# A change to a kernel

A Trainium2 kernel in Tile. Each change is traced through the code before it is run; then its result is given, and at the end why.

## The inputs

The reference program's inputs, by name, type and shape:

~~~text
L0_attn_x: float32 [4, 1024, 256]
L0_attn_wq: float32 [256, 256]
L0_attn_bq: float32 [256]
L0_attn_wk: float32 [256, 256]
L0_attn_bk: float32 [256]
L0_attn_wv: float32 [256, 256]
L0_attn_bv: float32 [256]
L0_attn_wo: float32 [256, 256]
L0_attn_bo: float32 [256]
L0_ffn_wqkv: float32 [2, 256, 1536]
L0_ffn_q_scale: float32 [2, 64]
L0_ffn_k_scale: float32 [2, 64]
L0_ffn_wo: float32 [2, 512, 256]
L0_ffn_ln_g: float32 [2, 256]
L0_ffn_ln_b: float32 [2, 256]
L0_ffn_w1: float32 [2, 256, 1364]
L0_ffn_b1: float32 [2, 1364]
L0_ffn_w2: float32 [2, 682, 256]
L0_ffn_b2: float32 [2, 256]
~~~

## The kernel

This version passes the check below. Parts that the changes do not touch are left out, as marked.

~~~python
from contextlib import ExitStack
import numpy as np
import concourse.bass as bass
import concourse.tile as tile
from concourse import mybir
from concourse._compat import with_exitstack
from concourse.masks import make_identity
F32 = mybir.dt.float32
AF = mybir.ActivationFunctionType
ALU = mybir.AluOpType
AX = mybir.AxisListType
PSUM = bass.MemoryType.PSUM
P = 128
B, T, D = 4, 1024, 256
NW = T // P
NT = B * NW
EPS = 1e-5
NEG = -1.0e30
H, HD, STRIP = 16, 16, 32
NC4 = H // 4
ONE = HD
VW = HD + 1
ASCALE = 0.25
DEPTH, LH, LD = 2, 8, 64
INNER = LH * LD
HID = 682
NF = 6
REST = HID - (NF - 1) * P
N1 = 2 * NF - 1
HALF = D // 2
GRP = 4
NCOL = 4 + DEPTH * (4 + N1)
# ... lines 33 to 50 left out
):
    nc = tc.nc
    const = ctx.enter_context(tc.tile_pool(name="const", bufs=1))
    y_sb = const.tile([P, NT, D], F32, name="y_sb")
    keep = ctx.enter_context(tc.tile_pool(name="keep", bufs=1, space=bass.MemoryType.DRAM))
    x_keep = keep.tile([B, P, NW, D], F32, name="x_keep")
    la = ctx.enter_context(tc.tile_pool(name="la", bufs=1))
    actx = ExitStack()
    xpool = actx.enter_context(tc.tile_pool(name="xpool", bufs=2))
    xs = {}
    def load_x(b, t0, t1):
        if t0 == 0:
            xs[b] = xpool.tile([P, NW, D], F32, tag="x", name=f"x_{b}")
        nc.sync.dma_start(
            xs[b][:, t0:t1, :], x[b, t0 * P : t1 * P, :].rearrange("(t p) d -> p t d", p=P),
        )
    load_x(0, 0, NW // 2)
    load_x(0, NW // 2, NW)
    layer = {}
    def load_attn(l):
        wqkv_sb = la.tile([P, 2, 3 * INNER], F32, tag="wqkv", name=f"wqkv_{l}")
        nc.sync.dma_start(wqkv_sb, wqkv[l].rearrange("(c p) n -> p c n", p=P))
        sc_sb = la.tile([P, 1, 4 * LD], F32, tag="sc", name=f"sc_{l}")
        nc.sync.dma_start(sc_sb, scales[l : l + 1].partition_broadcast(P))
        tab = (la if l == 0 else f1).tile([P, NW, 4 * LD], F32, tag="tab", name=f"tab_{l}")
        nc.sync.dma_start(tab, rope.rearrange("(w p) n -> p w n", p=P))
        layer[l] = dict(
            wqkv=wqkv_sb, sc=sc_sb, flat=tab,
            tab=tab.rearrange("p w (a s d) -> p w a s d", a=2, s=2),
        )
    def scale_tab(l):
        tab = layer[l]["flat"]
        nc.gpsimd.tensor_tensor(
            tab, tab, layer[l]["sc"].to_broadcast([P, NW, 4 * LD]), ALU.mult
        )
    def load_out(l):
        wlo_sb = la.tile([P, NC4, D], F32, tag="wlo", name=f"wlo_{l}")
        nc.sync.dma_start(wlo_sb, wlo[l].rearrange("(c p) n -> p c n", p=P))
        layer[l].update(wlo=wlo_sb)
    cols_sb = const.tile([P, NCOL], F32, name="cols_sb")
    rows_sb = const.tile([P, 2 + DEPTH, D], F32, name="rows_sb")
    ident = const.tile([P, P], F32, name="ident")
    make_identity(nc, ident)
    mhalf = const.tile([P, 16], F32, name="mhalf")
    nc.gpsimd.memset(mhalf, -0.5)
    zero = const.tile([P, 1], F32, name="zero")
    nc.gpsimd.memset(zero, 0.0)
    def masked(m, pattern, mult):
        nc.gpsimd.memset(m, 0.0)
        nc.gpsimd.affine_select(
            out=m, in_=m, compare_op=ALU.is_ge, fill=NEG, base=0, pattern=[[pattern, P]],
            channel_multiplier=mult,
        )
    mask_w = const.tile([P, 2 * P], F32, name="mask_w")
    masked(mask_w[:, 0:P], 1, -1)
    masked(mask_w[:, P : 2 * P], -1, 1)
    def rstd(pool, var, n, name):
        ve = pool.tile([P, NW], F32, tag="ve", name=f"ve_{name}")
        nc.vector.tensor_scalar_add(ve[:, 0:n], var, EPS)
        rs = pool.tile([P, NW], F32, tag="rs", name=f"rs_{name}")
        nc.gpsimd.tensor_tensor(rs[:, 0:n], ve[:, 0:n], mhalf[:, 0:n], ALU.pow)
        return rs
    with actx:
        aw = actx.enter_context(tc.tile_pool(name="aw", bufs=1))
        a1 = actx.enter_context(tc.tile_pool(name="a1", bufs=1))
        a2 = actx.enter_context(tc.tile_pool(name="a2", bufs=2))
        a3 = actx.enter_context(tc.tile_pool(name="a3", bufs=3))
        a5 = actx.enter_context(tc.tile_pool(name="a5", bufs=5))
        a8 = actx.enter_context(tc.tile_pool(name="a8", bufs=6))
        pat = actx.enter_context(tc.tile_pool(name="pat", bufs=3, space=PSUM))
        pas = actx.enter_context(tc.tile_pool(name="pas", bufs=3, space=PSUM))
        pa1 = actx.enter_context(tc.tile_pool(name="pa1", bufs=2, space=PSUM))
        def one(name):
            return pa1.tile([P, 512], F32, tag="one", name=name)
        mask_c = aw.tile([P, 512], F32, name="mask_c")
        nc.gpsimd.memset(mask_c, 0.0)
        masked(mask_c[:, 384:512], -1, 1)
        wq_sb = aw.tile([P, 2, D], F32, name="wq_sb")
        wk_sb = aw.tile([P, 2, D], F32, name="wk_sb")
        wv_sb = aw.tile([P, 2, D], F32, name="wv_sb")
        wo_sb = aw.tile([P, 2, D], F32, name="wo_sb")
        nc.sync.dma_start(wq_sb, wq.rearrange("(c p) n -> p c n", p=P))
        nc.sync.dma_start(wk_sb, wk.rearrange("(c p) n -> p c n", p=P))
        nc.sync.dma_start(cols_sb, cols)
        nc.sync.dma_start(wv_sb, wv.rearrange("(c p) n -> p c n", p=P))
        nc.sync.dma_start(rows_sb, rows.partition_broadcast(P))
        nc.sync.dma_start(wo_sb, wo.rearrange("(c p) n -> p c n", p=P))
        v_sb = []
        for i in range(2):
            v_sb.append(aw.tile([P, NW, H * VW + HD], F32, name=f"v_sb{i}"))
        qbuf = [aw.tile([P, T], F32, name=f"qbuf{i}") for i in range(3)]
        kbuf = [aw.tile([P, T], F32, name=f"kbuf{i}") for i in range(4)]
        nmax = []
        for i in range(NW):
            m = aw.tile([P, 4, STRIP], F32, name=f"nmax{i}")
# ... lines 146 to 160 left out
        NCH = B * NC4
        UNITS_T = [(0, kt) for kt in range(4)] + [(1, kt) for kt in range(8)]
        UNITS_M = (
# ... lines 164 to 166 left out
        NU = 12
        WARM = 26
        LAG = 2
        stats, xnTs, qTms, dense, avs_, mxs = {}, {}, {}, {}, {}, {}
        qTs, kTs = (lambda n: qbuf[n % 3]), (lambda n: kbuf[n % 4])
        def norm(b, t0=0, t1=NW):
            if t0 == 0:
                xnTs[b] = a1.tile([P, 2, T], F32, tag="xnT", name=f"xnT_{b}")
            mv = a5.tile([P, NW, 2], F32, tag="mv", name=f"mv_{b}_{t0}")
            for t in range(t0, t1):
                st = a2.tile([P, 6], F32, tag="st", name=f"st_{b}_{t}")
                nc.vector.bn_stats(st, xs[b][:, t, :])
                nc.vector.bn_aggr(mv[:, t, :], st)
            rs = rstd(a5, mv[:, t0:t1, 1], t1 - t0, f"a{b}_{t0}")
            for t in range(t0, t1):
                stats[b, "t", t] = (mv[:, t, 0:1], rs[:, t - t0 : t - t0 + 1])
        def prep_x(b, t2):
            for t in (2 * t2, 2 * t2 + 1):
                xn = a3.tile([P, D], F32, tag="xn", name=f"xn_{b}_{t}")
                mean, rs = stats.pop((b, "t", t))
                nc.vector.tensor_scalar(xn, xs[b][:, t, :], mean, rs, ALU.subtract, ALU.mult)
                stats[b, "xn", t] = xn
        def prep_a(b, t2):
            pt = one(f"pxn_{b}_{t2}")
            for i in range(2):
                xn = stats.pop((b, "xn", 2 * t2 + i))
                for c in range(2):
                    o = c * 256 + i * P
                    nc.tensor.transpose(pt[:, o : o + P], xn[:, c * P : (c + 1) * P], ident)
            nc.scalar.copy(
                xnTs[b][:, :, t2 * 256 : (t2 + 1) * 256], pt.rearrange("p (c n) -> p c n", c=2)
            )
        def prep_b(b, t2):
# ... lines 200 to 207 left out
            for i in range(2):
                nc.vector.tensor_tensor(
# ... lines 210 to 213 left out
                    rows_sb[:, 0, :].rearrange("p (h d) -> p h d", h=H),
                    ALU.add,
                )
            xb = xs[b][:, 2 * t2 : 2 * t2 + 2, :]
            nc.gpsimd.tensor_tensor(
                xb, xb, rows_sb[:, 1:2, :].to_broadcast([P, 2, D]), ALU.add
            )
        def project(b, d, which, h):
            if h == 0:
                dense[b, d, which] = a1.tile(
                    [P, T], F32, tag=f"dense{which}", name=f"dense{which}_{b}_{d}"
                )
            dst, wt = dense[b, d, which], (wq_sb, wk_sb)[which]
            pp = one(f"pp_{b}_{d}_{which}_{h}")
            ts = slice(h * 256, (h + 1) * 256)
            for k in range(2):
                nc.tensor.matmul(
                    pp[:, 0:256], lhsT=wt[:, k, d * P : (d + 1) * P], rhs=xnTs[b][:, k, ts],
                    start=(k == 0), stop=(k == 1),
                )
            nc.scalar.activation(
                dst[:, ts], pp[:, 0:256], AF.Identity,
                bias=cols_sb[:, which * 2 + d : which * 2 + d + 1],
            )
        def spread(n, h, kq=nc.sync):
            b, c = divmod(n, NC4)
            ts = slice(h * 512, (h + 1) * 512)
            for which, dst in enumerate((qTs(n), kTs(n))):
                for j in range(4):
                    r = (c % 2) * 64 + j * HD
                    (kq if which else nc.sync).dma_start(
                        dst[STRIP * j : STRIP * j + HD, ts],
                        dense[b, c // 2, which][r : r + HD, ts],
                    )
        def pair(n, u, pr):
# ... lines 249 to 253 left out
            def bank(pool, h):
                p, tag = ((pat, "t"), (pas, "s"))[pool]
                return p.tile([P, 512], F32, tag=tag, name=f"{'ts'[pool]}_{n}_{u}_{h}")
# ... lines 257 to 278 left out
            if sh:
                if i >= 4 and piece == 0 and pr == 0:
                    mxs[n + 1, i] = a5.tile([P, 4, 2], F32, tag="mx", name=f"mx_{n + 1}_{i}")
                for h in sh:
# ... lines 283 to 286 left out
                    if diag:
                        junk = a2.tile([P, 512], F32, tag="junk", name=f"junk_{n}_{u}_{h}")
# ... lines 289 to 298 left out
            for h in th:
                if h % 2 == 0:
                    et = a8.tile([P, 2, 512], F32, tag="et", name=f"et_{n}_{u}_{h}")
# ... lines 302 to 313 left out
        def put_maxima(n, qb):
            if qb == 0:
                qTms[n] = a2.tile([P, T], F32, tag="qTm", name=f"qTm_{n}")
            pm = one(f"pm_{n}_{qb}")
            for i in range(4):
                nc.tensor.transpose(
                    pm[:, i * P : (i + 1) * P],
                    nmax[4 * qb + i].rearrange("p j s -> p (j s)"), ident,
                )
            qs = slice(qb * 512, (qb + 1) * 512)
            nc.vector.tensor_tensor(qTms[n][:, qs], qTs(n)[:, qs], pm, ALU.subtract)
        def products(n, u):
# ... lines 326 to 338 left out
            if kt == 4 * qb + 3:
                avs = a2.tile([P, 512], F32, tag="avs", name=f"avs_{n}_{qb}")
                nc.scalar.copy(avs, av)
                avs_[n, "out", qb] = avs
        def put_out(n, qb):
# ... lines 344 to 349 left out
            rec = a2.tile([P, 4, 4, 1], F32, tag="rec", name=f"rec_{n}_{qb}")
# ... lines 351 to 359 left out
        def out_a(b, t2):
            pt = one(f"pot_{b}_{t2}")
            for i in range(2):
                for c in range(2):
                    o = (2 * i + c) * P
                    nc.tensor.transpose(
                        pt[:, o : o + P], y_sb[:, b * NW + 2 * t2 + i, c * P : (c + 1) * P], ident
                    )
            oTs[b, t2] = a2.tile([P, 2, 2, P], F32, tag="oT", name=f"oT_{b}_{t2}")
            nc.scalar.copy(oTs[b, t2].rearrange("p i c n -> p (i c n)"), pt)
        def out_b(b, t2):
# ... lines 371 to 381 left out
            mv = a2.tile([P, 2, 2], F32, tag="mvo", name=f"mvo_{b}_{t2}")
            for i in range(2):
                st = a2.tile([P, 6], F32, tag="sto", name=f"sto_{b}_{t2}_{i}")
# ... lines 385 to 388 left out
        def out_c(b, t2):
            mv, rs = stats.pop((b, t2))
            for i in range(2):
                t = 2 * t2 + i
                nc.vector.tensor_scalar(
                    y_sb[:, b * NW + t, :], xs[b][:, t, :], mv[:, i, 0:1], rs[:, i : i + 1],
                    ALU.subtract, ALU.mult,
                )
            if t2 == 3:
                nc.sync.dma_start(x_keep[b], xs.pop(b))
                if b + 2 < B:
                    load_x(b + 2, 0, NW)
        def fillers(n):
            b, c = divmod(n, NC4)
            f = [[] for _ in range(NU)]
            def put(u, fn, *a):
                f[u].append((fn, a))
            def spreads(u, h):
                put(u, spread, n + 2, h)
                put(u, spread, n + 3, h)
            def outs(ob, t2, u):
                put(u, out_a, ob, t2)
                put(u + 1, out_b, ob, t2)
                if u + 2 < NU:
                    put(u + 2, out_c, ob, t2)
            def quarters(pb, d, first, *slots):
                for i, u in enumerate(slots):
                    put(u, project, pb, d, (first + i) % 2, (first + i) // 2)
# ... lines 417 to 461 left out
        ):
# ... lines 463 to 483 left out
            for n in range(-1, NCH):
# ... lines 485 to 495 left out
                if n == 1:
                    load_attn(0)
                    load_out(0)
                if n == 3:
                    scale_tab(0)
# ... lines 501 to 517 left out
    lw = ctx.enter_context(tc.tile_pool(name="lw", bufs=1))
    f1 = ctx.enter_context(tc.tile_pool(name="f1", bufs=1))
    f2 = ctx.enter_context(tc.tile_pool(name="f2", bufs=2))
    f3 = ctx.enter_context(tc.tile_pool(name="f3", bufs=3))
    f4 = ctx.enter_context(tc.tile_pool(name="f4", bufs=4))
    f16 = ctx.enter_context(tc.tile_pool(name="f16", bufs=16))
    ps = ctx.enter_context(tc.tile_pool(name="ps", bufs=8, space=PSUM))
    def one(name):
        return ps.tile([P, 512], F32, tag="one", name=name)
    NG = NW // GRP
    groups = [
        (l, b, g) for l in range(DEPTH) for bp in range(0, B, 2) for g in range(NG)
        for b in (bp, bp + 1)
    ]
    wins = [(G, b, l, GRP * g + i) for G, (l, b, g) in enumerate(groups) for i in range(GRP)]
    N = len(wins)
    state, ffn, keys = {}, {}, {}
    def load_ffn(l):
        w1_sb = lw.tile([P, 2, N1 * P], F32, tag="w1", name=f"w1_{l}")
        nc.sync.dma_start(w1_sb, w1[l].rearrange("(c p) n -> p c n", p=P))
        c0 = 4 + l * (4 + N1)
        layer[l].update(
            w1=w1_sb, lg=cols_sb[:, c0 : c0 + 2], lb=cols_sb[:, c0 + 2 : c0 + 4],
            b1=cols_sb[:, c0 + 4 : c0 + 4 + N1],
        )
    def load_ffn2(l):
        w2_sb = lw.tile([P, NF, D], F32, tag="w2", name=f"w2_{l}")
        nc.sync.dma_start(w2_sb, w2[l].rearrange("(c p) n -> p c n", p=P))
        layer[l].update(w2=w2_sb)
    def ytile(n):
        _, b, _, w = wins[n]
        return b * NW + w
    def transposed(n):
        G, b, l, w = wins[n]
        t = ytile(n)
        pt = one(f"py_{n}")
        for c in range(2):
            nc.tensor.transpose(pt[:, c * P : (c + 1) * P], y_sb[:, t, c * P : (c + 1) * P], ident)
        hT = f2.tile([P, 2, P + 1], F32, tag="hT", name=f"hT_{n}")
        nc.scalar.copy(hT[:, :, 1 : P + 1], pt[:, 0:D].rearrange("p (c n) -> p c n", c=2))
        if w == 0:
            nc.scalar.copy(hT[:, 1, 0:1], zero)
        else:
            nc.scalar.copy(hT[:, 1, 0:1], state[b, "edge"])
        edge = f4.tile([P, 1], F32, tag="edge", name=f"edge_{n}")
        nc.scalar.copy(edge, hT[:, 1, P : P + 1])
        state[b, "edge"] = edge
        state[n, "hT"] = hT
    def qkv(n):
        G, b, l, w = wins[n]
        hT = state.pop((n, "hT"))
        lhs = (hT[:, 0, 1 : P + 1], hT[:, 1, 0:P])
        wt, tab5 = layer[l]["wqkv"], layer[l]["tab"]
        pq = [one(f"p{x}_{n}") for x in "qkv"]
        for i in range(3):
            for c in range(2):
                nc.tensor.matmul(
                    pq[i], lhsT=lhs[c], rhs=wt[:, c, i * INNER : (i + 1) * INNER],
                    start=(c == 0), stop=(c == 1),
                )
        m2 = f1.tile([P, 2, INNER], F32, tag="m2", name=f"m2_{n}")
        rot = f2.tile([P, 2, INNER], F32, tag="rot", name=f"rot_{n}")
        m3 = f1.tile([P, 2, INNER], F32, tag="m3", name=f"m3_{n}")
        hd = LD // 2
        for a in range(2):
            nc.scalar.activation(m2[:, a, :], pq[a], AF.Square)
            q3 = pq[a].rearrange("p (h d) -> p h d", h=LH)
            nc.vector.tensor_tensor(
                rot[:, a, :].rearrange("p (h d) -> p h d", h=LH), q3,
                tab5[:, w, a, 0:1, :].to_broadcast([P, LH, LD]), ALU.mult,
            )
            m33 = m3[:, a, :].rearrange("p (h d) -> p h d", h=LH)
            for lo, hi in ((0, hd), (hd, 0)):
                nc.vector.tensor_tensor(
                    m33[:, :, lo : lo + hd], q3[:, :, hi : hi + hd],
                    tab5[:, w, a, 1:2, lo : lo + hd].to_broadcast([P, LH, hd]), ALU.mult,
                )
        last = w % GRP == GRP - 1
        vt = (f2 if last else f4).tile(
            [P, INNER], F32, tag="vtl" if last else "vt", name=f"vt_{n}"
        )
        nc.scalar.copy(vt, pq[2])
        state[n, "vt"] = vt
        ss = f2.tile([P, 2 * LH], F32, tag="ss", name=f"ss_{n}")
        nc.vector.tensor_reduce(
            ss, m2.rearrange("p a (h d) -> p (a h) d", d=LD), AX.X, ALU.add
        )
        nc.vector.tensor_scalar_max(ss, ss, 1e-24)
        nc.gpsimd.tensor_tensor(rot, rot, m3, ALU.add)
        rn = f2.tile([P, 2 * LH, 1], F32, tag="rn", name=f"rn_{n}")
        nc.gpsimd.tensor_tensor(rn[:, :, 0], ss, mhalf, ALU.pow)
        rot3 = rot.rearrange("p a (h d) -> p (a h) d", d=LD)
        nc.gpsimd.tensor_tensor(rot3, rot3, rn.to_broadcast([P, 2 * LH, LD]), ALU.mult)
        state[n, "rot"] = rot
    def turn(n):
        G, b, l, w = wins[n]
        rot = state.pop((n, "rot"))
        qT = f2.tile([P, 4, P], F32, tag="lqT", name=f"lqT_{n}")
        if (b, l) not in keys:
            keys[b, l] = f1.tile(
                [P, 4, (GRP + 1) * P], F32, tag=f"keys{b % 2}", name=f"keys{l}_{b}"
            )
        kr, i0 = keys[b, l], w % GRP
        for a in range(2):
            pt = one(f"pt{a}_{n}")
            for i in range(4):
                nc.tensor.transpose(
                    pt[:, i * P : (i + 1) * P], rot[:, a, i * P : (i + 1) * P], ident
                )
            p3 = pt.rearrange("p (c n) -> p c n", c=4)
            if a == 0:
                nc.scalar.copy(qT, p3)
            else:
                nc.vector.tensor_copy(kr[:, :, (i0 + 1) * P : (i0 + 2) * P], p3)
                if i0 == GRP - 1 and w + 1 < NW:
                    nc.scalar.copy(kr[:, :, 0:P], p3)
        own = state.pop((n, "vt"))
        state[n, "qT"] = qT
        state[n, "blocks"] = ([] if w == 0 else [(0, state[b, "kv"])]) + [(1, own)]
        state[b, "kv"] = own
    def scores(n, g):
        G, b, l, w = wins[n]
        qT, kr = state[n, "qT"], keys[b, l]
        lo = P if w == 0 else 0
        k0 = (w % GRP) * P
        if g == 0:
            for k in ("mx", "nmx", "sum", "rsum"):
                state[n, k] = f2.tile([P, LH], F32, tag=f"l{k}", name=f"l{k}_{n}")
        mx, nmx, sums = (state[n, k] for k in ("mx", "nmx", "sum"))
        s = [one(f"ls_{n}_{g}_{par}") for par in range(2)]
        for ch in range(2):
            o = ch * 256
            for par in range(2):
                r = slice(64 * par, 64 * par + 64)
                nc.tensor.matmul(
                    s[par][:, o + lo : o + 256], lhsT=qT[r, 2 * g + ch, :],
                    rhs=kr[r, 2 * g + ch, k0 + lo : k0 + 256], start=True, stop=True,
                )
        es = []
        for ch in range(2):
            for par in range(2):
                h = 4 * g + 2 * ch + par
                e = f16.tile([P, 2 * P], F32, tag="e", name=f"e_{n}_{h}")
                nc.vector.tensor_tensor_reduce(
                    out=e[:, lo:], in0=s[par][:, ch * 256 + lo : (ch + 1) * 256],
                    in1=mask_w[:, lo:], scale=1.0, scalar=-3.0e38, op0=ALU.add,
                    op1=ALU.max, accum_out=mx[:, h : h + 1],
                )
                es.append(e)
        hs = slice(4 * g, 4 * g + 4)
        nc.vector.tensor_scalar_mul(nmx[:, hs], mx[:, hs], -1.0)
        for i, e in enumerate(es):
            h = 4 * g + i
            nc.scalar.activation(
                e[:, lo:], e[:, lo:], AF.Exp, bias=nmx[:, h : h + 1], accum_out=sums[:, h : h + 1]
            )
        state[n, "e", g] = es
    def scale_e(n, g):
        lo = P if wins[n][3] == 0 else 0
        sums, rsum = state[n, "sum"], state[n, "rsum"]
        hs = slice(4 * g, 4 * g + 4)
        nc.vector.reciprocal(rsum[:, hs], sums[:, hs])
        for i, e in enumerate(state[n, "e", g]):
            h = 4 * g + i
            nc.gpsimd.tensor_scalar(
                e[:, lo:], e[:, lo:], rsum[:, h : h + 1], 1.0, ALU.mult, ALU.mult
            )
    def turn_e(n, c):
        G, b, l, w = wins[n]
        lo = P if w == 0 else 0
        es = state[n, "e", c // 2][2 * (c % 2) : 2 * (c % 2) + 2]
        pe = one(f"pe_{n}_{c}")
        for par in range(2):
            for blk, _ in state[n, "blocks"]:
                o = par * 256 + blk * P
                nc.tensor.transpose(pe[:, o : o + P], es[par][:, blk * P : (blk + 1) * P], ident)
        eT = f4.tile([P, 2, 2 * P], F32, tag="eT", name=f"eT_{n}_{c}")
        src = pe.rearrange("p (a n) -> p a n", a=2)[:, :, lo:]
        if c % 2:
            nc.scalar.copy(eT[:, :, lo:], src)
        else:
            nc.vector.tensor_copy(eT[:, :, lo:], src)
        state[n, "eT", c] = eT
    def weigh(n, c):
        blocks = state[n, "blocks"]
        if c == 0:
            state[n, "po"] = one(f"plo_{n}")
        po, eT = state[n, "po"], state.pop((n, "eT", c))
        for i, (blk, v_) in enumerate(blocks):
            for par in range(2):
                h = 2 * c + par
                nc.tensor.matmul(
                    po[64 * par : 64 * par + 64, c * P : (c + 1) * P],
                    lhsT=v_[:, h * LD : (h + 1) * LD], rhs=eT[:, par, blk * P : (blk + 1) * P],
                    start=(i == 0), stop=(i == len(blocks) - 1), skip_group_check=True,
                )
        if c == 3:
            oT = f2.tile([P, 4, P], F32, tag="loT", name=f"loT_{n}")
            nc.scalar.copy(oT.rearrange("p c n -> p (c n)"), po)
            state[n, "oT"] = oT
    def attend(n):
        G, b, l, w = wins[n]
        oT, wt = state.pop((n, "oT")), layer[l]["wlo"]
        pw = one(f"pw_{n}")
        for c in range(4):
            nc.tensor.matmul(
                pw[:, 0:D], lhsT=oT[:, c, :], rhs=wt[:, c, :], start=(c == 0), stop=(c == 3)
            )
        t = ytile(n)
        nc.vector.tensor_tensor(y_sb[:, t, :], pw[:, 0:D], y_sb[:, t, :], ALU.add)
        for k in [k for k in state if k[0] == n]:
            if k[1] not in ("edge", "kv") or len(k) > 2:
                del state[k]
        if w % GRP < GRP - 1:
            return
        t0 = t - GRP + 1
        if w < GRP:
            hs = f4.tile([P, GRP, HALF], F32, tag="hs", name=f"hs_{G}")
            nc.gpsimd.memset(hs[0:1, 0, :], 0.0)
        else:
            hs = ffn.pop((l, b, "hs"))
        for r0, r1 in ((0, 112), (112, P - 1)):
            nc.sync.dma_start(hs[r0 + 1 : r1 + 1], y_sb[r0:r1, t0 : t0 + GRP, HALF:D])
        nc.sync.dma_start(hs[0:1, 1:GRP], y_sb[P - 1 : P, t0 : t0 + GRP - 1, HALF:D])
        ffn[G, "hs"] = hs
        if w + 1 < NW:
            nxt = f4.tile([P, GRP, HALF], F32, tag="hs", name=f"hsn_{G}")
            nc.sync.dma_start(nxt[0:1, 0, :], y_sb[P - 1 : P, t, HALF:D])
            ffn[l, b, "hs"] = nxt
        if l == DEPTH - 1:
            xr = f1.tile([P, GRP, D], F32, tag="xr", name=f"xr_{G}")
            nc.sync.dma_start(xr, x_keep[b, :, t0 - b * NW : t0 - b * NW + GRP, :])
            ffn[G, "xr"] = xr
    def f_norm(G):
        l, b, g = groups[G]
        t0 = b * NW + GRP * g
        hs = ffn[G, "hs"]
        mv = f2.tile([P, GRP, 2], F32, tag="fmv", name=f"fmv_{G}")
        for i in range(GRP):
            st = f3.tile([P, 2, 6], F32, tag="fst", name=f"fst_{G}_{i}")
            nc.vector.bn_stats(st[:, 0, :], y_sb[:, t0 + i, 0:HALF])
            nc.vector.bn_stats(st[:, 1, :], hs[:, i, :])
            nc.vector.bn_aggr(mv[:, i, :], st.rearrange("p a n -> p (a n)"))
        ffn[G, "mv"] = (mv, rstd(f2, mv[:, :, 1], GRP, f"f{G}"))
    def f_hn(G):
# ... lines 763 to 766 left out
        for i in range(GRP):
            hn = f4.tile([P, D], F32, tag="hn", name=f"hn_{G}_{i}")
# ... lines 769 to 774 left out
        yg = y_sb[:, t0 : t0 + GRP, :]
        nc.gpsimd.tensor_tensor(
            yg, yg, rows_sb[:, 2 + l : 3 + l, :].to_broadcast([P, GRP, D]), ALU.add
# ... lines 778 to 780 left out
    def f_turn(G):
# ... lines 782 to 789 left out
        hnT = f1.tile([P, 2, GRP * P], F32, tag="hnT", name=f"hnT_{G}")
# ... lines 791 to 796 left out
        act = f1.tile([P, NF, GRP * P], F32, tag="act", name=f"act_{G}")
        nc.gpsimd.memset(act[64:P, NF - 1, :], 0.0)
        ffn[G, "act"] = act
    def f_up(G, f):
        l, b, g = groups[G]
        hnT, act, wt, b1 = ffn[G, "hnT"], ffn[G, "act"], layer[l]["w1"], layer[l]["b1"]
        pg = {}
        rest = f == NF - 1
        for half, ff in ((1, NF - 1 + f), (0, f))[: 1 if rest else 2]:
# ... lines 806 to 811 left out
        ge = f2.tile([P, GRP * P], F32, tag="ge", name=f"ge_{G}_{f}")
# ... lines 813 to 826 left out
        act, wt = ffn[G, "act"], layer[l]["w2"]
# ... lines 828 to 842 left out
    F_PLAN = {
# ... lines 844 to 847 left out
    F_LAG = 2
    F_END = max(F_PLAN)
    def feed(n, place):
        q = 3 * (n - (GRP + F_LAG)) + place
        for G in range(max(0, (q - F_END) // (3 * GRP)), min(len(groups) - 1, q // (3 * GRP)) + 1):
            i = q - 3 * GRP * G
            for fn, *a in F_PLAN.get(i, []):
                fn(G, *a)
            if G == len(groups) // DEPTH - 1:
                if i == 14:
                    load_ffn(1)
                if i == 17:
                    load_ffn2(1)
    with tc.manual_schedule(
        engines={
            mybir.EngineType.PE, mybir.EngineType.Activation, mybir.EngineType.DVE,
            mybir.EngineType.Pool,
        }
    ):
        load_ffn(0)
        load_ffn2(0)
        transposed(0)
        half = N // DEPTH
        for n in range(N + F_LAG + F_END // 3 + 1):
            if n < N:
                qkv(n)
                if n == half - 1:
                    load_attn(1)
                    scale_tab(1)
            if 0 <= n - 3 < N:
                attend(n - 3)
                if n - 3 == half - 1:
                    load_out(1)
            a, e = n - 1, n - 2
            has_a, has_e = 0 <= a < N, 0 <= e < N
            if has_a:
                turn(a)
            if has_e:
                for c in range(4):
                    turn_e(e, c)
            if n + 1 < N:
                transposed(n + 1)
            feed(n, 0)
            if has_a:
                scores(a, 0)
                scores(a, 1)
            if has_e:
                for c in range(4):
                    weigh(e, c)
            feed(n, 1)
            if has_a:
                scale_e(a, 0)
                scale_e(a, 1)
            feed(n, 2)
def rope_table():
    f = np.float32
    half = np.arange(0, LD, 2, dtype=f)
    inv = f(1.0) / np.power(f(10000.0), half / f(LD))
    t = np.arange(T, dtype=f)
    fr = t[:, None] * inv[None, :]
    fr = np.concatenate([fr, fr], -1)
    base = (half + f(0.4 * LD)) / f(1.4 * LD)
    power = (t - f(T // 2)) / f(64.0)
    scale = np.power(base[None, :], power[:, None])
    scale = np.concatenate([scale, scale], -1)
    cos, sin = np.cos(fr), np.sin(fr)
    sin = np.concatenate([-sin[:, : LD // 2], sin[:, LD // 2 :]], -1)
    parts = [cos * scale * f(8.0), sin * scale * f(8.0), cos / scale, sin / scale]
    return np.concatenate(parts, -1).astype(f)
def kernel(**inputs):
# ... lines 918 to 921 left out
    def hidden(w):
        w = w.reshape(*w.shape[:-1], 2, HID)
        full = w[..., : HID - REST]
        rest = np.concatenate([w[..., HID - REST :], np.zeros((*w.shape[:-1], P // 2 - REST), f)], -1)
        flat = lambda v: v.reshape(*v.shape[:-2], -1)
        return np.concatenate([flat(full), flat(rest)], -1)
    def columns(v):
        return v.reshape(-1, P).T
# ... lines 930 to 951 left out
    nc = bacc.Bacc("TRN2", target_bir_lowering=False, num_devices=1)
    args = [
        nc.dram_tensor(k, a.shape, mybir.dt.from_np(a.dtype), kind="ExternalInput").ap()
        for k, a in arrays.items()
    ]
    args.append(nc.dram_tensor("out_0_dram", (B, T, D), F32, kind="ExternalOutput").ap())
# ... lines 958 to 962 left out
~~~

## The check

Each version is built for the chip and then run in the instruction-level simulator with its race detector on. The run must end, and the outputs must be finite and agree with the reference within bounds. A version can fail by a data race, a semaphore race, a deadlock, NaN or inf, wrong values, a read of memory that it has not written, or a refusal by the build. The simulator fills memory that was never written with NaN and refuses most reads of bytes that still belong to an earlier tile. Tile gives a tile its slot at its first write; tiles of one tag take their slots in the order in which the code first writes them, while other ready work may be reordered; a deadlock over slots is found when the kernel is built.

## Change 1, to the kernel above

~~~diff
--- before.py
+++ after.py
@@ -29,6 +29,8 @@
 N1 = 2 * NF - 1
 HALF = D // 2
 GRP = 4
+SEGQ, SEGK, NSEG = 2 * LH, 2 * LH + 4, 2 * LH + 8
+FAST = (4, 2)
 NCOL = 4 + DEPTH * (4 + N1)
 @with_exitstack
 def kernel_body(
@@ -70,25 +72,28 @@
     def load_attn(l):
         wqkv_sb = la.tile([P, 2, 3 * INNER], F32, tag="wqkv", name=f"wqkv_{l}")
         nc.sync.dma_start(wqkv_sb, wqkv[l].rearrange("(c p) n -> p c n", p=P))
-        sc_sb = la.tile([P, 1, 4 * LD], F32, tag="sc", name=f"sc_{l}")
-        nc.sync.dma_start(sc_sb, scales[l : l + 1].partition_broadcast(P))
-        tab = (la if l == 0 else f1).tile([P, NW, 4 * LD], F32, tag="tab", name=f"tab_{l}")
-        nc.sync.dma_start(tab, rope.rearrange("(w p) n -> p w n", p=P))
-        layer[l] = dict(
-            wqkv=wqkv_sb, sc=sc_sb, flat=tab,
-            tab=tab.rearrange("p w (a s d) -> p w a s d", a=2, s=2),
-        )
-    def scale_tab(l):
-        tab = layer[l]["flat"]
+        layer.setdefault(l, {}).update(wqkv=wqkv_sb)
+    def load_tab(l, i):
+        if i == 0:
+            sc_sb = la.tile([P, 1, 4 * LD], F32, tag="sc", name=f"sc_{l}")
+            nc.sync.dma_start(sc_sb, scales[l : l + 1].partition_broadcast(P))
+            layer.setdefault(l, {}).update(sc=sc_sb)
+        tab = la.tile([P, GRP, 4 * LD], F32, tag=f"tab{i}", name=f"tab{i}_{l}")
+        rows = rope[i * GRP * P : (i + 1) * GRP * P, :]
+        nc.sync.dma_start(tab, rows.rearrange("(w p) n -> p w n", p=P))
+        layer[l]["flat", i] = tab
+        layer[l]["tab", i] = tab.rearrange("p w (a s d) -> p w a s d", a=2, s=2)
+    def scale_tab(l, i):
+        tab = layer[l]["flat", i]
         nc.gpsimd.tensor_tensor(
-            tab, tab, layer[l]["sc"].to_broadcast([P, NW, 4 * LD]), ALU.mult
+            tab, tab, layer[l]["sc"].to_broadcast([P, GRP, 4 * LD]), ALU.mult
         )
     def load_out(l):
         wlo_sb = la.tile([P, NC4, D], F32, tag="wlo", name=f"wlo_{l}")
         nc.sync.dma_start(wlo_sb, wlo[l].rearrange("(c p) n -> p c n", p=P))
         layer[l].update(wlo=wlo_sb)
     cols_sb = const.tile([P, NCOL], F32, name="cols_sb")
-    rows_sb = const.tile([P, 2 + DEPTH, D], F32, name="rows_sb")
+    rows_sb = const.tile([P, DEPTH, D], F32, name="rows_sb")
     ident = const.tile([P, P], F32, name="ident")
     make_identity(nc, ident)
     mhalf = const.tile([P, 16], F32, name="mhalf")
@@ -101,9 +106,10 @@
             out=m, in_=m, compare_op=ALU.is_ge, fill=NEG, base=0, pattern=[[pattern, P]],
             channel_multiplier=mult,
         )
-    mask_w = const.tile([P, 2 * P], F32, name="mask_w")
+    mask_w = const.tile([P, 3 * P], F32, name="mask_w")
     masked(mask_w[:, 0:P], 1, -1)
     masked(mask_w[:, P : 2 * P], -1, 1)
+    masked(mask_w[:, 2 * P :], 1, -1)
     def rstd(pool, var, n, name):
         ve = pool.tile([P, NW], F32, tag="ve", name=f"ve_{name}")
         nc.vector.tensor_scalar_add(ve[:, 0:n], var, EPS)
@@ -133,7 +139,9 @@
         nc.sync.dma_start(wk_sb, wk.rearrange("(c p) n -> p c n", p=P))
         nc.sync.dma_start(cols_sb, cols)
         nc.sync.dma_start(wv_sb, wv.rearrange("(c p) n -> p c n", p=P))
-        nc.sync.dma_start(rows_sb, rows.partition_broadcast(P))
+        rows_c = aw.tile([P, 2, D], F32, name="rows_c")
+        nc.sync.dma_start(rows_c, rows[0:2].partition_broadcast(P))
+        nc.sync.dma_start(rows_sb, rows[2:].partition_broadcast(P))
         nc.sync.dma_start(wo_sb, wo.rearrange("(c p) n -> p c n", p=P))
         v_sb = []
         for i in range(2):
@@ -211,12 +219,12 @@
                         :, :, 0:HD
                     ],
                     pv[:, i * D : (i + 1) * D].rearrange("p (h d) -> p h d", h=H),
-                    rows_sb[:, 0, :].rearrange("p (h d) -> p h d", h=H),
+                    rows_c[:, 0, :].rearrange("p (h d) -> p h d", h=H),
                     ALU.add,
                 )
             xb = xs[b][:, 2 * t2 : 2 * t2 + 2, :]
             nc.gpsimd.tensor_tensor(
-                xb, xb, rows_sb[:, 1:2, :].to_broadcast([P, 2, D]), ALU.add
+                xb, xb, rows_c[:, 1:2, :].to_broadcast([P, 2, D]), ALU.add
             )
         def project(b, d, which, h):
             if h == 0:
@@ -495,9 +503,12 @@
                     f[11] = [(project, (0, 1, 0, 0))]
                 if n == 1:
                     load_attn(0)
+                    load_tab(0, 0)
+                    load_tab(0, 1)
                     load_out(0)
                 if n == 3:
-                    scale_tab(0)
+                    scale_tab(0, 0)
+                    scale_tab(0, 1)
                 for u in range(NU):
                     pair(n, u, 0)
                     m, w = (n, u - LAG) if u >= LAG else (n - 1, u - LAG + NU)
@@ -520,7 +531,7 @@
     f2 = ctx.enter_context(tc.tile_pool(name="f2", bufs=2))
     f3 = ctx.enter_context(tc.tile_pool(name="f3", bufs=3))
     f4 = ctx.enter_context(tc.tile_pool(name="f4", bufs=4))
-    f16 = ctx.enter_context(tc.tile_pool(name="f16", bufs=16))
+    f5 = ctx.enter_context(tc.tile_pool(name="f5", bufs=5))
     ps = ctx.enter_context(tc.tile_pool(name="ps", bufs=8, space=PSUM))
     def one(name):
         return ps.tile([P, 512], F32, tag="one", name=name)
@@ -531,7 +542,14 @@
     ]
     wins = [(G, b, l, GRP * g + i) for G, (l, b, g) in enumerate(groups) for i in range(GRP)]
     N = len(wins)
-    state, ffn, keys = {}, {}, {}
+    state, ffn = {}, {}
+    ring_sb = f1.tile([P, 3 * NSEG * P + 2 * 4 * P], F32, name="ring_sb")
+    ring = ring_sb[:, 0 : 3 * NSEG * P].rearrange("p (s k n) -> p s k n", s=3, k=NSEG)
+    edges = ring_sb[:, 3 * NSEG * P :].rearrange("p (b k n) -> p b k n", b=2, k=4)
+    turned = f1.tile([P, NSEG, 4, 32], F32, name="turned")
+    nc.gpsimd.memset(turned, 0.0)
+    def fast(n):
+        return n < FAST[0] or n >= N - FAST[1]
     def load_ffn(l):
         w1_sb = lw.tile([P, 2, N1 * P], F32, tag="w1", name=f"w1_{l}")
         nc.sync.dma_start(w1_sb, w1[l].rearrange("(c p) n -> p c n", p=P))
@@ -567,7 +585,7 @@
         G, b, l, w = wins[n]
         hT = state.pop((n, "hT"))
         lhs = (hT[:, 0, 1 : P + 1], hT[:, 1, 0:P])
-        wt, tab5 = layer[l]["wqkv"], layer[l]["tab"]
+        wt, tab5 = layer[l]["wqkv"], layer[l]["tab", w // GRP]
         pq = [one(f"p{x}_{n}") for x in "qkv"]
         for i in range(3):
             for c in range(2):
@@ -584,131 +602,170 @@
             q3 = pq[a].rearrange("p (h d) -> p h d", h=LH)
             nc.vector.tensor_tensor(
                 rot[:, a, :].rearrange("p (h d) -> p h d", h=LH), q3,
-                tab5[:, w, a, 0:1, :].to_broadcast([P, LH, LD]), ALU.mult,
+                tab5[:, w % GRP, a, 0:1, :].to_broadcast([P, LH, LD]), ALU.mult,
             )
             m33 = m3[:, a, :].rearrange("p (h d) -> p h d", h=LH)
             for lo, hi in ((0, hd), (hd, 0)):
                 nc.vector.tensor_tensor(
                     m33[:, :, lo : lo + hd], q3[:, :, hi : hi + hd],
-                    tab5[:, w, a, 1:2, lo : lo + hd].to_broadcast([P, LH, hd]), ALU.mult,
+                    tab5[:, w % GRP, a, 1:2, lo : lo + hd].to_broadcast([P, LH, hd]), ALU.mult,
                 )
         last = w % GRP == GRP - 1
-        vt = (f2 if last else f4).tile(
+        vt = (f3 if last else f5).tile(
             [P, INNER], F32, tag="vtl" if last else "vt", name=f"vt_{n}"
         )
         nc.scalar.copy(vt, pq[2])
-        state[n, "vt"] = vt
+        state[n, "vt"], state[n, "rot"], state[n, "m"] = vt, rot, (m2, m3)
+    def rotate(n):
+        rot = state[n, "rot"]
+        m2, m3 = state.pop((n, "m"))
         ss = f2.tile([P, 2 * LH], F32, tag="ss", name=f"ss_{n}")
         nc.vector.tensor_reduce(
             ss, m2.rearrange("p a (h d) -> p (a h) d", d=LD), AX.X, ALU.add
         )
-        nc.vector.tensor_scalar_max(ss, ss, 1e-24)
         nc.gpsimd.tensor_tensor(rot, rot, m3, ALU.add)
         rn = f2.tile([P, 2 * LH, 1], F32, tag="rn", name=f"rn_{n}")
+        nc.gpsimd.tensor_scalar_max(ss, ss, 1e-24)
         nc.gpsimd.tensor_tensor(rn[:, :, 0], ss, mhalf, ALU.pow)
         rot3 = rot.rearrange("p a (h d) -> p (a h) d", d=LD)
         nc.gpsimd.tensor_tensor(rot3, rot3, rn.to_broadcast([P, 2 * LH, LD]), ALU.mult)
-        state[n, "rot"] = rot
+    def before(n):
+        G, b, l, w = wins[n]
+        if w % GRP == 0:
+            return edges[:, b % 2], True
+        return ring[:, n % 3, SEGK:NSEG], n % 3 == 2
+    def settle(n):
+        G, b, l, w = wins[n]
+        own = state.pop((n, "vt"))
+        if w == 0:
+            state[n, "blocks"] = [(1, own)]
+        else:
+            behind = before(n)[1]
+            state[n, "blocks"] = [(1 - behind, own), (int(behind), state[b, "kv"])]
+        state[b, "kv"] = own
+    def stage(n, e):
+        k0, k1 = NSEG, 0
+        if n is not None:
+            nc.vector.transpose(
+                turned[:, SEGQ:NSEG].rearrange("p k j r -> p (k j r)"),
+                state.pop((n, "rot")).rearrange("p a d -> p (a d)"),
+            )
+            settle(n)
+            k0, k1 = SEGQ, NSEG
+        if e is not None:
+            for g in range(2):
+                dst = turned[:, LH * g : LH * g + LH]
+                src = state.pop((e, "e", g))
+                if wins[e][3] == 0:
+                    dst = dst.rearrange("p (h b) j r -> p h b (j r)", b=2)[:, :, 1, :]
+                    src = src[:, :, P : 2 * P]
+                else:
+                    dst = dst.rearrange("p k j r -> p (k j r)")
+                    src = src.rearrange("p h k -> p (h k)")
+                nc.vector.transpose(dst, src)
+            k0, k1 = 0, max(k1, SEGQ)
+        if k1 == 0:
+            return
+        i = (n + 1 if n is not None else e) % 3
+        for a in range(4):
+            for j in range(4):
+                nc.sync.dma_start(
+                    ring[32 * j : 32 * j + 32, i, k0:k1, 32 * a : 32 * a + 32],
+                    turned[32 * a : 32 * a + 32, k0:k1, j, :],
+                )
     def turn(n):
-        G, b, l, w = wins[n]
         rot = state.pop((n, "rot"))
-        qT = f2.tile([P, 4, P], F32, tag="lqT", name=f"lqT_{n}")
-        if (b, l) not in keys:
-            keys[b, l] = f1.tile(
-                [P, 4, (GRP + 1) * P], F32, tag=f"keys{b % 2}", name=f"keys{l}_{b}"
-            )
-        kr, i0 = keys[b, l], w % GRP
-        for a in range(2):
+        for a, k in ((0, SEGQ), (1, SEGK)):
             pt = one(f"pt{a}_{n}")
             for i in range(4):
                 nc.tensor.transpose(
                     pt[:, i * P : (i + 1) * P], rot[:, a, i * P : (i + 1) * P], ident
                 )
-            p3 = pt.rearrange("p (c n) -> p c n", c=4)
-            if a == 0:
-                nc.scalar.copy(qT, p3)
-            else:
-                nc.vector.tensor_copy(kr[:, :, (i0 + 1) * P : (i0 + 2) * P], p3)
-                if i0 == GRP - 1 and w + 1 < NW:
-                    nc.scalar.copy(kr[:, :, 0:P], p3)
-        own = state.pop((n, "vt"))
-        state[n, "qT"] = qT
-        state[n, "blocks"] = ([] if w == 0 else [(0, state[b, "kv"])]) + [(1, own)]
-        state[b, "kv"] = own
+            copy = nc.vector.tensor_copy if a else nc.scalar.copy
+            copy(ring[:, (n + 1) % 3, k : k + 4], pt.rearrange("p (c n) -> p c n", c=4))
+        settle(n)
+    def keep_edge(n):
+        G, b, l, w = wins[n]
+        if w % GRP == GRP - 1 and w + 1 < NW:
+            nc.scalar.copy(edges[:, b % 2], ring[:, (n + 1) % 3, SEGK:NSEG])
     def scores(n, g):
         G, b, l, w = wins[n]
-        qT, kr = state[n, "qT"], keys[b, l]
-        lo = P if w == 0 else 0
-        k0 = (w % GRP) * P
+        mine = ring[:, (n + 1) % 3]
+        other, behind = before(n)
+        lo, m0 = (P if w == 0 else 0), (P if w and behind else 0)
         if g == 0:
             for k in ("mx", "nmx", "sum", "rsum"):
                 state[n, k] = f2.tile([P, LH], F32, tag=f"l{k}", name=f"l{k}_{n}")
         mx, nmx, sums = (state[n, k] for k in ("mx", "nmx", "sum"))
         s = [one(f"ls_{n}_{g}_{par}") for par in range(2)]
         for ch in range(2):
-            o = ch * 256
+            o, c = ch * 256, 2 * g + ch
             for par in range(2):
                 r = slice(64 * par, 64 * par + 64)
+                keys = mine[r, SEGK + c, :]
+                if w:
+                    first, second = (keys, other[r, c, :])[:: 1 if behind else -1]
+                    keys = bass.AP(
+                        first.tensor, first.offset,
+                        [first.ap[0], (second.offset - first.offset, 2), (1, P)],
+                    )
                 nc.tensor.matmul(
-                    s[par][:, o + lo : o + 256], lhsT=qT[r, 2 * g + ch, :],
-                    rhs=kr[r, 2 * g + ch, k0 + lo : k0 + 256], start=True, stop=True,
-                )
-        es = []
+                    s[par][:, o + lo : o + 256], lhsT=mine[r, SEGQ + c, :], rhs=keys,
+                    start=True, stop=True,
+                )
+        e = f4.tile([P, 4, 2 * P], F32, tag="e", name=f"e_{n}_{g}")
         for ch in range(2):
             for par in range(2):
-                h = 4 * g + 2 * ch + par
-                e = f16.tile([P, 2 * P], F32, tag="e", name=f"e_{n}_{h}")
+                i = 2 * ch + par
+                h = 4 * g + i
                 nc.vector.tensor_tensor_reduce(
-                    out=e[:, lo:], in0=s[par][:, ch * 256 + lo : (ch + 1) * 256],
-                    in1=mask_w[:, lo:], scale=1.0, scalar=-3.0e38, op0=ALU.add,
+                    out=e[:, i, lo:], in0=s[par][:, ch * 256 + lo : (ch + 1) * 256],
+                    in1=mask_w[:, m0 + lo : m0 + 2 * P], scale=1.0, scalar=-3.0e38, op0=ALU.add,
                     op1=ALU.max, accum_out=mx[:, h : h + 1],
                 )
-                es.append(e)
         hs = slice(4 * g, 4 * g + 4)
         nc.vector.tensor_scalar_mul(nmx[:, hs], mx[:, hs], -1.0)
-        for i, e in enumerate(es):
+        for i in range(4):
             h = 4 * g + i
             nc.scalar.activation(
-                e[:, lo:], e[:, lo:], AF.Exp, bias=nmx[:, h : h + 1], accum_out=sums[:, h : h + 1]
-            )
-        state[n, "e", g] = es
+                e[:, i, lo:], e[:, i, lo:], AF.Exp, bias=nmx[:, h : h + 1],
+                accum_out=sums[:, h : h + 1],
+            )
+        state[n, "e", g] = e
     def scale_e(n, g):
         lo = P if wins[n][3] == 0 else 0
-        sums, rsum = state[n, "sum"], state[n, "rsum"]
+        sums, rsum, e = state[n, "sum"], state[n, "rsum"], state[n, "e", g]
         hs = slice(4 * g, 4 * g + 4)
         nc.vector.reciprocal(rsum[:, hs], sums[:, hs])
-        for i, e in enumerate(state[n, "e", g]):
+        for i in range(4):
             h = 4 * g + i
             nc.gpsimd.tensor_scalar(
-                e[:, lo:], e[:, lo:], rsum[:, h : h + 1], 1.0, ALU.mult, ALU.mult
+                e[:, i, lo:], e[:, i, lo:], rsum[:, h : h + 1], 1.0, ALU.mult, ALU.mult
             )
     def turn_e(n, c):
-        G, b, l, w = wins[n]
-        lo = P if w == 0 else 0
-        es = state[n, "e", c // 2][2 * (c % 2) : 2 * (c % 2) + 2]
+        lo = P if wins[n][3] == 0 else 0
+        e = state[n, "e", c // 2]
         pe = one(f"pe_{n}_{c}")
         for par in range(2):
             for blk, _ in state[n, "blocks"]:
                 o = par * 256 + blk * P
-                nc.tensor.transpose(pe[:, o : o + P], es[par][:, blk * P : (blk + 1) * P], ident)
-        eT = f4.tile([P, 2, 2 * P], F32, tag="eT", name=f"eT_{n}_{c}")
-        src = pe.rearrange("p (a n) -> p a n", a=2)[:, :, lo:]
-        if c % 2:
-            nc.scalar.copy(eT[:, :, lo:], src)
-        else:
-            nc.vector.tensor_copy(eT[:, :, lo:], src)
-        state[n, "eT", c] = eT
+                nc.tensor.transpose(
+                    pe[:, o : o + P], e[:, 2 * (c % 2) + par, blk * P : (blk + 1) * P], ident
+                )
+        dst = ring[:, n % 3, 4 * c : 4 * c + 4].rearrange("p (a b) n -> p a (b n)", a=2)[:, :, lo:]
+        copy = nc.scalar.copy if c % 2 else nc.vector.tensor_copy
+        copy(dst, pe.rearrange("p (a n) -> p a n", a=2)[:, :, lo:])
     def weigh(n, c):
         blocks = state[n, "blocks"]
         if c == 0:
             state[n, "po"] = one(f"plo_{n}")
-        po, eT = state[n, "po"], state.pop((n, "eT", c))
+        po, eT = state[n, "po"], ring[:, n % 3]
         for i, (blk, v_) in enumerate(blocks):
             for par in range(2):
                 h = 2 * c + par
                 nc.tensor.matmul(
                     po[64 * par : 64 * par + 64, c * P : (c + 1) * P],
-                    lhsT=v_[:, h * LD : (h + 1) * LD], rhs=eT[:, par, blk * P : (blk + 1) * P],
+                    lhsT=v_[:, h * LD : (h + 1) * LD], rhs=eT[:, 2 * h + blk, :],
                     start=(i == 0), stop=(i == len(blocks) - 1), skip_group_check=True,
                 )
         if c == 3:
@@ -774,7 +831,7 @@
             ffn[G, "hn", i] = hn
         yg = y_sb[:, t0 : t0 + GRP, :]
         nc.gpsimd.tensor_tensor(
-            yg, yg, rows_sb[:, 2 + l : 3 + l, :].to_broadcast([P, GRP, D]), ALU.add
+            yg, yg, rows_sb[:, l : l + 1, :].to_broadcast([P, GRP, D]), ALU.add
         )
         if l == DEPTH - 1:
             nc.gpsimd.tensor_tensor(yg, yg, ffn.pop((G, "xr")), ALU.add)
@@ -845,12 +902,14 @@
         9: [(f_up, 2)], 10: [(f_up, 3)], 11: [(f_up, 4)], 12: [(f_up, 5)], 14: [(f_down, 0)],
         15: [(f_down, 1)], 16: [(f_down, 2)], 17: [(f_down, 3)],
     }
-    F_LAG = 2
+    F_LAG = 4
     F_END = max(F_PLAN)
+    def f_start(G):
+        sooner = 6 if G == 0 else 3 if G == len(groups) - 1 else 0
+        return 3 * (GRP * G + GRP + F_LAG) - sooner
     def feed(n, place):
-        q = 3 * (n - (GRP + F_LAG)) + place
-        for G in range(max(0, (q - F_END) // (3 * GRP)), min(len(groups) - 1, q // (3 * GRP)) + 1):
-            i = q - 3 * GRP * G
+        for G in range(len(groups)):
+            i = 3 * n + place - f_start(G)
             for fn, *a in F_PLAN.get(i, []):
                 fn(G, *a)
             if G == len(groups) // DEPTH - 1:
@@ -861,43 +920,52 @@
     with tc.manual_schedule(
         engines={
             mybir.EngineType.PE, mybir.EngineType.Activation, mybir.EngineType.DVE,
-            mybir.EngineType.Pool,
+            mybir.EngineType.Pool, mybir.EngineType.SP,
         }
     ):
         load_ffn(0)
         load_ffn2(0)
         transposed(0)
         half = N // DEPTH
-        for n in range(N + F_LAG + F_END // 3 + 1):
+        def at(n, late, soon):
+            return [w for w in range(N) if w + (soon if fast(w) else late) == n]
+        for n in range(f_start(len(groups) - 1) // 3 + F_END // 3 + 2):
+            for w in at(n, 5, 3):
+                attend(w)
+                if w == half - 1:
+                    load_out(1)
             if n < N:
                 qkv(n)
                 if n == half - 1:
                     load_attn(1)
-                    scale_tab(1)
-            if 0 <= n - 3 < N:
-                attend(n - 3)
-                if n - 3 == half - 1:
-                    load_out(1)
-            a, e = n - 1, n - 2
-            has_a, has_e = 0 <= a < N, 0 <= e < N
-            if has_a:
-                turn(a)
-            if has_e:
+            r, m = ((w if 0 <= w < N and not fast(w) else None) for w in (n - 1, n - 3))
+            stage(r, m)
+            for w in at(n, 10 * N, 1):
+                turn(w)
+            if n < N:
+                rotate(n)
+            for w in at(n, 10 * N, 2):
                 for c in range(4):
-                    turn_e(e, c)
+                    turn_e(w, c)
             if n + 1 < N:
                 transposed(n + 1)
+            if n in (half - 8, half):
+                load_tab(1, n // half)
             feed(n, 0)
-            if has_a:
-                scores(a, 0)
-                scores(a, 1)
-            if has_e:
+            now = at(n, 2, 1)
+            for w in now:
+                scores(w, 0)
+                scores(w, 1)
+                keep_edge(w)
+            for w in at(n, 4, 2):
                 for c in range(4):
-                    weigh(e, c)
+                    weigh(w, c)
+            if n in (half - 7, half + 1):
+                scale_tab(1, n // half)
             feed(n, 1)
-            if has_a:
-                scale_e(a, 0)
-                scale_e(a, 1)
+            for w in now:
+                scale_e(w, 0)
+                scale_e(w, 1)
             feed(n, 2)
 def rope_table():
     f = np.float32
@@ -949,7 +1017,7 @@
         "w2": np.concatenate([w2, np.zeros((DEPTH, NF * P - HID, D), f)], 1),
     }
     arrays = {f"in_{k}_dram": np.ascontiguousarray(v) for k, v in arrays.items()}
-    nc = bacc.Bacc("TRN2", target_bir_lowering=False, num_devices=1)
+    nc = bacc.Bacc("TRN2", target_bir_lowering=False, num_devices=1, dynamic_dma_scratch_size=1024)
     args = [
         nc.dram_tensor(k, a.shape, mybir.dt.from_np(a.dtype), kind="ExternalInput").ap()
         for k, a in arrays.items()
~~~

### Trace

1. Hunks in order.
   - Constants `SEGQ=16, SEGK=20, NSEG=24`, `FAST=(4,2)`.
   - `load_tab`/`scale_tab` split the rope table into tags `tab0`, `tab1` in `la`, 4 windows each.
   - `rows_sb` shrinks to DEPTH rows; `rows_c` in `aw` takes the first two.
   - `mask_w` grows to 3P.
   - `f16` is replaced by `f5`.
   - `ring_sb` (3 slots of 24 segments plus two edges) and `turned` are new in `f1`.
   - `qkv` is split by `rotate`; `stage` does 32x32 vector transposes plus 16 DMAs; `turn`/`turn_e` stay for fast windows.
   - `scores` takes keys through a hand-built AP; `e` becomes [P,4,256] in `f4`.
   - `F_LAG=4`, `f_start`; SP joins the manual schedule; the main loop is retimed.
   - `dynamic_dma_scratch_size=1024`.

2. Does it fit in SBUF? Bytes per partition in the second phase, small tiles rounded up to 32:
   - const: 32768+160+2048+512+64+32+1536 = 37120.
   - la: 12288+1024+8192+4096 = 25600.
   - lw: 11264+6144 = 17408.
   - f1: m2 and m3 8192, ring (9216+1024)*4 = 40960, turned 12288, xr 4096, hnT 4096, act 12288 = 81920.
   - f2: about 9600*2 = 19200.
   - f3: 64*3+2048*3 = 6336.
   - f4: (4096+32+2048+1024)*4 = 28800.
   - f5: 10240.

   The total is 226624. The Trainium skill's SBUF page gives 224 KiB active, with a 16 KiB descriptor scratch taken off. With 1024 as scratch, about 228200 remain, so about 1.6 KB is spare. The sum counts only the printed allocations.

3. Scratch use: the printed DMAs are on `nc.sync`, which the DMA page calls HWDGE, with no SBUF descriptor ring. `spread` has a `kq` argument whose callers are left out, so nothing is claimed about them.

4. Table reuse. Groups run b0g0, b1g0, b0g1, b1g1, b2g0, b3g0, b2g1, b3g1. Layer 0 reads tab0 last in window 23, and `load_tab(1, 0)` comes at n=24. tab1 is read last in window 31, and its load comes at n=32 after `qkv(32)`, which uses tab0. Scaling is at 25 and 33; first uses are windows 32 and 40. `sc_1` replaces `sc_0` long after n=3. `layer.setdefault` creates layer 1 at n=24, before any `update`.

5. Ring slots, middle trip. Window w has q/k in slot (w+1)%3, staged at iteration w+1, read by its own scores at w+2 and by the next window's at w+3, overwritten at w+4. Its weights are in slot w%3, staged at w+3, read by `weigh` at w+4, overwritten at w+6. In `stage`, i=(n+1)%3 for r=n-1 and e=n-3 is the same slot, so one range 0:24 serves both.

6. First trips. Windows 0..3 are fast: turn at w+1, turn_e and weigh at w+2. At n=5, `stage(4, None)` writes slot 2, segments 16:24; window 1's keys there were last read at n=3. At n=7, `stage(6, 4)` writes slot 1, segments 0:24; window 1's weights there were read at 3. Window 4 is w=0 of b1, so the transposes leave the blk 0 segments untouched, yet the DMA reads them. Is that an unwritten read? `nc.gpsimd.memset(turned, 0.0)` covers it.

7. Last trips, N=64. At n=63, `stage(None, 60)` writes slot 0, segments 0:16, while `turn(62)` writes slot 0, 16:24: disjoint, and window 60's read of window 59's keys was at 62. At 64, `stage(None, 61)` writes slot 1; `turn(63)` overwrites keys that window 61 read at 63; `turn_e(62)` writes slot 2 after `weigh(59)` at 63. At 65, `turn_e(63)` writes slot 0 after `weigh(60)` at 64. Settle order is 61, 62, 63, so `state[b, "kv"]` stays right.

8. Transpose arithmetic: `turned[32a+x, k, j, r] = src[32a+r, 128k+32j+x]`. The DMA puts it in `ring[32j+x, i, k, 32a+r]`, a full transpose of each 128 block. Segment 8g+2i+blk equals `2 * h + blk` with h=4g+i, which `weigh` reads. Partitions come from dim 0 on both sides of each DMA.

9. Key order and masks. For n%3 = 0 or 1 the previous window lies lower and goes first with m0=0. For n%3=2, or for edges, its own keys go first, m0=P, and the mask is columns P:3P, own then previous; the third `masked` fills the latter. `blocks` uses `1 - behind` for own, in agreement. The AP step is always positive and under 10240 elements, within 16 bits. The operand is [64,2,128] against 256 output columns: equal counts, at most 512.

10. Edges: `keep_edge` copies after the scores of window 3 at n=4; window 8 reads at n=10. The next write to that half comes with window 19. Ordered by tile tracking on `ring_sb`.

11. Slots in program order. `vt` lives from w to weigh(w+1) at w+5; six consecutive windows hold at most five non-last ones, and five buffers exist. `vtl` of window 3 is read at 12; those of 7 and 11 come before, so three suffice. `e`: stage at w+3 precedes the next scores; at n=63 windows 61 and 62 hold four. `rot`: two. `loT` at n=64 has 60 and 62, both freed at the top of 65.

12. FFN timing. A slow group attends last at 4G+8, where `f_start` begins, later in that iteration. G=0 starts at 6, when window 3 attends. G=15 starts at 67; windows 61 and 63 attend at 66. The loop ends at n=73, and the last f_down is at 3*72+2.

13. G=15 starts only 9 places after G=14 instead of 12. Can `act` (one buffer) lock? The plan's early entries are left out. If f_turn(15) comes before f_down(14, 3), Pool's memset waits for PE. On PE, f_down(14, 2) and f_down(14, 3) need act14 and a PSUM slot. With attention over and eight banks, the few tiles of f_turn(15) and f_up(15, 0) leave slots free. PE therefore proceeds and releases act14; no cycle shows in the printed lines.

14. SP in fixed order: each DMA waits on work earlier in program order. `load_ffn(1)` at i=14 follows f_up(7, 5) at 12, and `load_ffn2(1)` follows f_down(7, 3) in the same feed. `load_out(1)` follows attend(31), before attend(32) at 37.

15. Legality: `ss` max moves to Pool on SBUF, reading what DVE reduced, so no PSUM is touched by Pool. `nc.vector.transpose` works in 32x32 blocks from SBUF to SBUF, as the vector page allows.

16. Weighing: no fault is established. The riskiest new access is the DMA write of ring segments against earlier readers, closed by the three-slot timing of steps 5 to 7 and by `i = (n + 1 if n is not None else e) % 3`. The remaining risks are the builder's view of the hand-built AP, the narrow space and the G=15 overlap. The forecast is a pass.

Verdict before the run: it passes the check (chance of passing: 75 in 100).

### Result

The version passed the check.

## Why change 1 passed

A near version deadlocked:

~~~text
DeadlockException: Deadlock detected!
Tile e_62_1_18713 (needed by I-18714, InstCustomDveAnt from kernel.py::719) is waiting for a slot of tag 'e' of pool 'f3' (bufs=3); all of that tag's slots are held by e_61_0_18661, e_61_1_18677, e_62_0_18697.
If the tiles on a line above must be live at the same time, raise bufs= for their tag or give some of them another tag.
  line 1024, in kernel: with tile.TileContext(nc) as tc:
~~~

From that version to this one:

~~~diff
--- before.py
+++ after.py
@@ -94,5 +94,5 @@
         layer[l].update(wlo=wlo_sb)
     cols_sb = const.tile([P, NCOL], F32, name="cols_sb")
-    rows_sb = const.tile([P, 2 + DEPTH, D], F32, name="rows_sb")
+    rows_sb = const.tile([P, DEPTH, D], F32, name="rows_sb")
     ident = const.tile([P, P], F32, name="ident")
     make_identity(nc, ident)
@@ -140,5 +140,7 @@
         nc.sync.dma_start(cols_sb, cols)
         nc.sync.dma_start(wv_sb, wv.rearrange("(c p) n -> p c n", p=P))
-        nc.sync.dma_start(rows_sb, rows.partition_broadcast(P))
+        rows_c = aw.tile([P, 2, D], F32, name="rows_c")
+        nc.sync.dma_start(rows_c, rows[0:2].partition_broadcast(P))
+        nc.sync.dma_start(rows_sb, rows[2:].partition_broadcast(P))
         nc.sync.dma_start(wo_sb, wo.rearrange("(c p) n -> p c n", p=P))
         v_sb = []
@@ -218,10 +220,10 @@
                     ],
                     pv[:, i * D : (i + 1) * D].rearrange("p (h d) -> p h d", h=H),
-                    rows_sb[:, 0, :].rearrange("p (h d) -> p h d", h=H),
+                    rows_c[:, 0, :].rearrange("p (h d) -> p h d", h=H),
                     ALU.add,
                 )
             xb = xs[b][:, 2 * t2 : 2 * t2 + 2, :]
             nc.gpsimd.tensor_tensor(
-                xb, xb, rows_sb[:, 1:2, :].to_broadcast([P, 2, D]), ALU.add
+                xb, xb, rows_c[:, 1:2, :].to_broadcast([P, 2, D]), ALU.add
             )
         def project(b, d, which, h):
@@ -712,5 +714,5 @@
                     start=True, stop=True,
                 )
-        e = f3.tile([P, 4, 2 * P], F32, tag="e", name=f"e_{n}_{g}")
+        e = f4.tile([P, 4, 2 * P], F32, tag="e", name=f"e_{n}_{g}")
         for ch in range(2):
             for par in range(2):
@@ -830,5 +832,5 @@
         yg = y_sb[:, t0 : t0 + GRP, :]
         nc.gpsimd.tensor_tensor(
-            yg, yg, rows_sb[:, 2 + l : 3 + l, :].to_broadcast([P, GRP, D]), ALU.add
+            yg, yg, rows_sb[:, l : l + 1, :].to_broadcast([P, GRP, D]), ALU.add
         )
         if l == DEPTH - 1:
~~~

The likeliest break was the count of live `e` tiles near the end. In steady state `stage` turns window n-3's two tiles before `scores` writes the next two, so two suffice. At n=63 `now = at(n, 2, 1)` gives 61 (slow, 61+2) and 62 (fast, 62+1). Their tiles `e_61_0`, `e_61_1`, `e_62_0` and `e_62_1` are all written there. Their last readers come at n=64: `stage(None, 61)` and `turn_e(62, c)`.

The near version's `f3` gave tag `e` three slots. The message names `e_62_1` as waiting while the other three hold every slot. The write is a vector instruction, and the transposes that would free 61's tiles stand later in the fixed DVE order, as does the `reciprocal` in `scale_e(62, 0)`, without which `turn_e(62, c)` cannot free `e_62_0`, so the cycle is certain. `e = f4.tile([P, 4, 2 * P], F32, tag="e", name=f"e_{n}_{g}")` gives the fourth slot. The need for four comes from the code, the shortage from the message.

A slot costs 4096 bytes. Moving two rows from `rows_sb` to `rows_c` in `aw`, closed with `actx`, returns 2048. By the printed allocations the phase totals 226624 of about 228200 bytes, if the scratch takes 1024 bytes per partition. Without the move it would be 228672, over by about 500 (not run).

On a chip. No chip run of this version is shown, and a pass in the simulator leaves that open.

The trace in hindsight. The forecast was right. Step 11 decided it: "at n=63 windows 61 and 62 hold four" is exactly the set the message lists, against four buffers in `f4`.

Step 7 is false in "window 60's read of window 59's keys was at 62". Window 60 has w=4, so `before` returns `edges[:, b % 2]`; 59 belongs to another batch. The last ring read of 59's keys is its own `scores` at 61. The overwrite at 63 stays safe. Step 5's "by the next window's at w+3" likewise holds only inside a group: a group's first window reads the edges or has no earlier keys.

The byte sum of step 2 recounts to 226624. Step 13 rested partly on the left-out plan; step 3 left `kq` open. The pass settles, for the build and simulator, the doubts over space, the hand-built AP and the G=15 overlap.

To carry over. When a fixed-order software pipeline gives its last iterations a shorter lag, count each tag's live tiles at the iteration where a slow and a fast window run the same stage together, and recount the partition bytes that the extra slot costs.
